# Attention operand preparation moved two chunks ahead on the three-slot ring, with mask loading turned into a stepped task

A Trainium2 kernel in raw Bass, reviewed for correctness before it was run.

## The reference

~~~python
import numpy as np
import jax
import jax.numpy as jnp
def _softmax(x, axis=-1):
    return jax.nn.softmax(x, axis=axis)
def _gelu(x):
    return jax.nn.gelu(x, approximate=True)
def _silu(x):
    return jax.nn.silu(x)
def _sigmoid(x):
    return jax.nn.sigmoid(x)
def _layernorm(x, axis=-1, eps=1e-05):
    m = jnp.mean(x, axis=axis, keepdims=True)
    v = jnp.var(x, axis=axis, keepdims=True)
    return (x - m) / jnp.sqrt(v + eps)
def _scatter_add(tgt, idx, src, axis=0):
    return tgt.at[idx].add(src)
def _segment_sum(src, seg, n):
    return jax.ops.segment_sum(src, seg, n)
kernel_name = 'mk_flamingo_gated_d2_seqx_r8_f777ac'
def setup_inputs(seed: int=0):
    np.random.seed(seed)
    _w = jnp.asarray
    def _rec_inputs():
        import jax
        import jax.numpy as jnp
        _rk = jax.random.key(seed)
        x = -0.0002928 + 1 * jax.random.normal(jax.random.fold_in(_rk, 1), (32, 128, 128), jnp.float32)
        _lenS = 128 - jax.random.randint(jax.random.fold_in(_rk, 7), (32,), 0, max(1, 128 // 4) + 1, jnp.int32)
        _lenS2 = 120 - jax.random.randint(jax.random.fold_in(_rk, 8), (32,), 0, max(1, 120 // 4) + 1, jnp.int32)
        _ctx_1024P = jax.random.normal(jax.random.fold_in(_rk, 11), (32, 16, 128), jnp.float32)
        _ctx_1024c = jax.random.dirichlet(jax.random.fold_in(_rk, 511), 0.3 * jnp.ones((16,), jnp.float32), (32, 120))
        _ctx_1024t = jnp.einsum('bsk,bkd->bsd', _ctx_1024c, _ctx_1024P)
        _ctx_1024t = _ctx_1024t * jax.lax.rsqrt(jnp.mean(jnp.square(_ctx_1024t)) + 1e-12) * 0.953939
        ctx_1024 = -1.39393e-06 + 0.999914 * (_ctx_1024t + 0.3 * jax.random.normal(jax.random.fold_in(_rk, 611), (32, 120, 128), jnp.float32))
        fside_BxSxS2_0 = jax.random.uniform(jax.random.fold_in(_rk, 12), (32, 128, 120), jnp.float32, 0.0, 1)
        _validS = jnp.arange(128)[None, :] < _lenS[:, None]
        _validS2 = jnp.arange(120)[None, :] < _lenS2[:, None]
        _causal = jnp.tril(jnp.ones((128, 128), dtype=bool))
        mask_BxSxS2_ik1 = jnp.where(jnp.broadcast_to(_validS2[:, None, :], (32, 128, 120)), 1, 0).astype(jnp.int32)
        mask_1x1xSxS2_bk1 = jnp.broadcast_to(_validS2[0:1, None, None, :], (1, 1, 128, 120))
        _g = jax.random.normal(jax.random.fold_in(_rk, 9001), (2, 2), jnp.float32)
        _g = jnp.sign(_g) * jnp.maximum(jnp.abs(_g), 1.0) + (_g == 0) * 1.0
        g_xattn = _g[0]
        g_ffn = _g[1]
        return (x, ctx_1024, fside_BxSxS2_0, mask_BxSxS2_ik1, mask_1x1xSxS2_bk1, g_xattn, g_ffn)
    x, ctx_1024, fside_BxSxS2_0, mask_BxSxS2_ik1, mask_1x1xSxS2_bk1, g_xattn, g_ffn = _rec_inputs()
    def _L0_xattn_setup():
        import jax, jax.numpy as jnp
        import numpy as np
        NUM_HEADS = 16
        HIDDEN = 128
        B, S = (2, 256)
        def _split_heads(x, H):
            b, s, d = x.shape
            return x.reshape(b, s, H, d // H).transpose(0, 2, 1, 3)
        key = jax.random.key(seed)
        ks = jax.random.split(key, 14)
        D = HIDDEN
        scale = 1.0 / np.sqrt(D)
        inp = {'query': jax.random.normal(ks[0], (B, S, D), jnp.float32), 'key_in': jax.random.normal(ks[1], (B, S, D), jnp.float32), 'value': jax.random.normal(ks[2], (B, S, D), jnp.float32), 'group_prob': jax.random.uniform(ks[3], (B, S, S), jnp.float32), 'mask': jax.random.randint(ks[4], (B, S, S), 0, 2, jnp.int32), 'wq_k': jax.random.normal(ks[5], (D, D), jnp.float32) * scale, 'wq_b': jnp.zeros((D,), jnp.float32), 'wk_k': jax.random.normal(ks[6], (D, D), jnp.float32) * scale, 'wk_b': jnp.zeros((D,), jnp.float32), 'wv_k': jax.random.normal(ks[7], (D, D), jnp.float32) * scale, 'wv_b': jnp.zeros((D,), jnp.float32), 'wo_k': jax.random.normal(ks[8], (D, D), jnp.float32) * scale, 'wo_b': jnp.zeros((D,), jnp.float32)}
        return inp
    _L0_xattn_all = _L0_xattn_setup()
    _L0_xattn_in = {k: v for k, v in _L0_xattn_all.items() if k in ('wq_k', 'wq_b', 'wk_k', 'wk_b', 'wv_k', 'wv_b', 'wo_k', 'wo_b')}
    del _L0_xattn_all
    def _L0_ffn_setup():
        import math
        import jax, jax.numpy as jnp
        import numpy as np
        B, S, D, H, E, K = (4, 256, 128, 512, 8, 2)
        CAPACITY_RATIO = 1.05
        key = jax.random.key(seed)
        k0, k1, k2, k3 = jax.random.split(key, 4)
        x = jax.random.normal(k0, (B, S, D), jnp.float32)
        Wg = jax.random.normal(k1, (D, E), jnp.float32) * 0.02
        W1 = jax.random.normal(k2, (E, D, H), jnp.float32) * 0.02
        b1 = jnp.zeros((E, H), jnp.float32)
        W2 = jax.random.normal(k3, (E, H, D), jnp.float32) * 0.02
        b2 = jnp.zeros((E, D), jnp.float32)
        return {'x': x, 'Wg': Wg, 'W1': W1, 'b1': b1, 'W2': W2, 'b2': b2}
    _L0_ffn_all = _L0_ffn_setup()
    _L0_ffn_in = {k: v for k, v in _L0_ffn_all.items() if k in ('Wg', 'W1', 'b1', 'W2', 'b2')}
    del _L0_ffn_all
    def _L1_xattn_setup():
        import jax, jax.numpy as jnp
        import numpy as np
        D_MODEL = 128
        NUM_HEADS = 16
        D_K = D_MODEL // NUM_HEADS
        B, S = (2, 256)
        NEG = -1000000000.0
        def _split_heads(x):
            b, s, _ = x.shape
            return x.reshape(b, s, NUM_HEADS, D_K).transpose(0, 2, 1, 3)
        key = jax.random.key(seed)
        ks = jax.random.split(key, 12)
        sc = 1.0 / np.sqrt(D_MODEL)
        inp = {'q': jax.random.normal(ks[0], (B, S, D_MODEL), jnp.float32), 'k': jax.random.normal(ks[1], (B, S, D_MODEL), jnp.float32), 'v': jax.random.normal(ks[2], (B, S, D_MODEL), jnp.float32), 'mask': jnp.triu(jnp.ones((S, S), bool), k=1)[None, None], 'w_q': jax.random.normal(ks[3], (D_MODEL, D_MODEL), jnp.float32) * sc, 'b_q': jnp.zeros((D_MODEL,), jnp.float32), 'w_k': jax.random.normal(ks[4], (D_MODEL, D_MODEL), jnp.float32) * sc, 'b_k': jnp.zeros((D_MODEL,), jnp.float32), 'w_v': jax.random.normal(ks[5], (D_MODEL, D_MODEL), jnp.float32) * sc, 'b_v': jnp.zeros((D_MODEL,), jnp.float32), 'w_o': jax.random.normal(ks[6], (D_MODEL, D_MODEL), jnp.float32) * sc, 'b_o': jnp.zeros((D_MODEL,), jnp.float32)}
        return inp
    _L1_xattn_all = _L1_xattn_setup()
    _L1_xattn_in = {k: v for k, v in _L1_xattn_all.items() if k in ('w_q', 'b_q', 'w_k', 'b_k', 'w_v', 'b_v', 'w_o', 'b_o')}
    del _L1_xattn_all
    def _L1_ffn_setup():
        import jax, jax.numpy as jnp
        import numpy as np
        TOP_K = 2
        EPS = 1e-09
        key = jax.random.key(seed)
        ks = jax.random.split(key, 6)
        B, T, D, H, E = (4, 256, 128, 256, 8)
        x = jax.random.normal(ks[0], (B, T, D), dtype=jnp.float32)
        Wg = jax.random.normal(ks[1], (E, D), dtype=jnp.float32) * 0.02
        W1 = jax.random.normal(ks[2], (E, 2 * H, D), dtype=jnp.float32) * 0.02
        b1 = jax.random.normal(ks[3], (E, 2 * H), dtype=jnp.float32) * 0.02
        Wo = jax.random.normal(ks[4], (D, H), dtype=jnp.float32) * 0.02
        bo = jax.random.normal(ks[5], (D,), dtype=jnp.float32) * 0.02
        return {'x': x, 'Wg': Wg, 'W1': W1, 'b1': b1, 'Wo': Wo, 'bo': bo}
    _L1_ffn_all = _L1_ffn_setup()
    _L1_ffn_in = {k: v for k, v in _L1_ffn_all.items() if k in ('Wg', 'W1', 'b1', 'Wo', 'bo')}
    del _L1_ffn_all
    return {'x': x, 'ctx_1024': ctx_1024, 'fside_BxSxS2_0': fside_BxSxS2_0, 'mask_BxSxS2_ik1': mask_BxSxS2_ik1, 'mask_1x1xSxS2_bk1': mask_1x1xSxS2_bk1, 'g_xattn': g_xattn, 'g_ffn': g_ffn, 'L0_xattn_wq_k': _L0_xattn_in['wq_k'], 'L0_xattn_wq_b': _L0_xattn_in['wq_b'], 'L0_xattn_wk_k': _L0_xattn_in['wk_k'], 'L0_xattn_wk_b': _L0_xattn_in['wk_b'], 'L0_xattn_wv_k': _L0_xattn_in['wv_k'], 'L0_xattn_wv_b': _L0_xattn_in['wv_b'], 'L0_xattn_wo_k': _L0_xattn_in['wo_k'], 'L0_xattn_wo_b': _L0_xattn_in['wo_b'], 'L0_ffn_Wg': _L0_ffn_in['Wg'], 'L0_ffn_W1': _L0_ffn_in['W1'], 'L0_ffn_b1': _L0_ffn_in['b1'], 'L0_ffn_W2': _L0_ffn_in['W2'], 'L0_ffn_b2': _L0_ffn_in['b2'], 'L1_xattn_w_q': _L1_xattn_in['w_q'], 'L1_xattn_b_q': _L1_xattn_in['b_q'], 'L1_xattn_w_k': _L1_xattn_in['w_k'], 'L1_xattn_b_k': _L1_xattn_in['b_k'], 'L1_xattn_w_v': _L1_xattn_in['w_v'], 'L1_xattn_b_v': _L1_xattn_in['b_v'], 'L1_xattn_w_o': _L1_xattn_in['w_o'], 'L1_xattn_b_o': _L1_xattn_in['b_o'], 'L1_ffn_Wg': _L1_ffn_in['Wg'], 'L1_ffn_W1': _L1_ffn_in['W1'], 'L1_ffn_b1': _L1_ffn_in['b1'], 'L1_ffn_Wo': _L1_ffn_in['Wo'], 'L1_ffn_bo': _L1_ffn_in['bo']}
def reference(x, ctx_1024, fside_BxSxS2_0, mask_BxSxS2_ik1, mask_1x1xSxS2_bk1, g_xattn, g_ffn, L0_xattn_wq_k, L0_xattn_wq_b, L0_xattn_wk_k, L0_xattn_wk_b, L0_xattn_wv_k, L0_xattn_wv_b, L0_xattn_wo_k, L0_xattn_wo_b, L0_ffn_Wg, L0_ffn_W1, L0_ffn_b1, L0_ffn_W2, L0_ffn_b2, L1_xattn_w_q, L1_xattn_b_q, L1_xattn_w_k, L1_xattn_b_k, L1_xattn_w_v, L1_xattn_b_v, L1_xattn_w_o, L1_xattn_b_o, L1_ffn_Wg, L1_ffn_W1, L1_ffn_b1, L1_ffn_Wo, L1_ffn_bo):
    import jax
    import jax.numpy as jnp
    def _L0_xattn_ref(query, key_in, value, group_prob, mask, wq_k, wq_b, wk_k, wk_b, wv_k, wv_b, wo_k, wo_b):
        import jax, jax.numpy as jnp
        import numpy as np
        NUM_HEADS = 16
        HIDDEN = 128
        B, S = (2, 256)
        def _split_heads(x, H):
            b, s, d = x.shape
            return x.reshape(b, s, H, d // H).transpose(0, 2, 1, 3)
        H = NUM_HEADS
        dh = query.shape[-1] // H
        q = _split_heads(query @ wq_k + wq_b, H)
        k = _split_heads(key_in @ wk_k + wk_b, H)
        v = _split_heads(value @ wv_k + wv_b, H)
        logits = jnp.einsum('bhqd,bhkd->bhqk', q, k) / jnp.sqrt(jnp.asarray(dh, q.dtype))
        neg = (1.0 - mask.astype(q.dtype)) * -1000000000.0
        logits = logits + neg[:, None, :, :]
        attn = jax.nn.softmax(logits, axis=-1)
        attn = attn * group_prob[:, None, :, :]
        out = jnp.einsum('bhqk,bhkd->bhqd', attn, v)
        out = out.transpose(0, 2, 1, 3).reshape(query.shape[0], -1, H * dh)
        return out @ wo_k + wo_b
    def _L0_ffn_ref(x, Wg, W1, b1, W2, b2):
        import math
        import jax, jax.numpy as jnp
        import numpy as np
        B, S, D, H, E, K = (4, 256, 128, 512, 8, 2)
        CAPACITY_RATIO = 1.05
        b, s, d = x.shape
        e = Wg.shape[1]
        n = b * s
        cap = int(math.ceil(n * K / e * CAPACITY_RATIO))
        xf = x.reshape(n, d)
        probs = jax.nn.softmax(xf @ Wg, axis=-1)
        topv, topi = jax.lax.top_k(probs, K)
        gates = topv / jnp.sum(topv, axis=-1, keepdims=True)
        eidx = topi.reshape(-1)
        oh = jax.nn.one_hot(eidx, e, dtype=jnp.int32)
        pos = jnp.sum(jnp.cumsum(oh, axis=0) * oh, axis=-1) - 1
        keep = pos < cap
        dest = jnp.where(keep, eidx * cap + pos, e * cap)
        xr = jnp.repeat(xf, K, axis=0)
        buf = jnp.zeros((e * cap + 1, d), x.dtype).at[dest].set(xr)
        expert_in = buf[:e * cap].reshape(e, cap, d)
        h = jax.nn.gelu(jnp.einsum('ecd,edh->ech', expert_in, W1) + b1[:, None, :])
        y = jnp.einsum('ech,ehd->ecd', h, W2) + b2[:, None, :]
        yf = jnp.concatenate([y.reshape(e * cap, d), jnp.zeros((1, d), y.dtype)], axis=0)
        gathered = yf[dest]
        w = (gates.reshape(-1) * keep.astype(gates.dtype))[:, None]
        out = (gathered * w).reshape(n, K, d).sum(axis=1).reshape(b, s, d)
        return out
    def _L1_xattn_ref(q, k, v, mask, w_q, b_q, w_k, b_k, w_v, b_v, w_o, b_o):
        import jax, jax.numpy as jnp
        import numpy as np
        D_MODEL = 128
        NUM_HEADS = 16
        D_K = D_MODEL // NUM_HEADS
        B, S = (2, 256)
        NEG = -1000000000.0
        def _split_heads(x):
            b, s, _ = x.shape
            return x.reshape(b, s, NUM_HEADS, D_K).transpose(0, 2, 1, 3)
        qp = _split_heads(q @ w_q.T + b_q)
        kp = _split_heads(k @ w_k.T + b_k)
        vp = _split_heads(v @ w_v.T + b_v)
        scores = jnp.einsum('bhqd,bhkd->bhqk', qp, kp) / jnp.sqrt(jnp.float32(D_K))
        scores = jnp.where(mask, NEG, scores)
        attn = jax.nn.softmax(scores, axis=-1)
        out = jnp.einsum('bhqk,bhkd->bhqd', attn, vp)
        out = out.transpose(0, 2, 1, 3).reshape(q.shape[0], -1, D_MODEL)
        return out @ w_o.T + b_o
    def _L1_ffn_ref(x, Wg, W1, b1, Wo, bo):
        import jax, jax.numpy as jnp
        import numpy as np
        TOP_K = 2
        EPS = 1e-09
        E = Wg.shape[0]
        gate_logits = jnp.einsum('btd,ed->bte', x, Wg)
        gate_scores = jax.nn.softmax(gate_logits, axis=-1)
        topk_val, topk_idx = jax.lax.top_k(gate_scores, TOP_K)
        topk_val = topk_val / (topk_val.sum(axis=-1, keepdims=True) + EPS)
        comb = (jax.nn.one_hot(topk_idx, E, dtype=x.dtype) * topk_val[..., None]).sum(axis=-2)
        out = jnp.zeros_like(x)
        for e in range(E):
            h = jnp.einsum('btd,hd->bth', x, W1[e]) + b1[e]
            a, b = jnp.split(h, 2, axis=-1)
            g = a * jax.nn.sigmoid(b)
            eo = jnp.einsum('bth,dh->btd', g, Wo) + bo
            out = out + eo * comb[..., e:e + 1]
        return out
    x = x + jnp.tanh(g_xattn[0]) * _L0_xattn_ref(_layernorm(x, axis=-1), ctx_1024, ctx_1024, fside_BxSxS2_0, mask_BxSxS2_ik1, L0_xattn_wq_k, L0_xattn_wq_b, L0_xattn_wk_k, L0_xattn_wk_b, L0_xattn_wv_k, L0_xattn_wv_b, L0_xattn_wo_k, L0_xattn_wo_b)
    x = x + jnp.tanh(g_ffn[0]) * _L0_ffn_ref(_layernorm(x, axis=-1), L0_ffn_Wg, L0_ffn_W1, L0_ffn_b1, L0_ffn_W2, L0_ffn_b2)
    x = x + jnp.tanh(g_xattn[1]) * _L1_xattn_ref(_layernorm(x, axis=-1), ctx_1024, ctx_1024, mask_1x1xSxS2_bk1, L1_xattn_w_q, L1_xattn_b_q, L1_xattn_w_k, L1_xattn_b_k, L1_xattn_w_v, L1_xattn_b_v, L1_xattn_w_o, L1_xattn_b_o)
    x = x + jnp.tanh(g_ffn[1]) * _L1_ffn_ref(_layernorm(x, axis=-1), L1_ffn_Wg, L1_ffn_W1, L1_ffn_b1, L1_ffn_Wo, L1_ffn_bo)
    return x
_drawn_inputs = setup_inputs
def setup_inputs(seed=0):
    import zlib
    import numpy as np
    out = dict(_drawn_inputs(seed))
    spreads = {'g_ffn': (-1.0, 0.6),
     'L0_xattn_wq_b': (0.0, 0.8),
     'L0_xattn_wk_b': (0.0, 0.8),
     'L0_xattn_wv_b': (0.0, 0.1),
     'L0_xattn_wo_b': (0.0, 0.1),
     'L0_ffn_b1': (0.0, 0.8),
     'L0_ffn_b2': (0.0, 0.1),
     'L1_xattn_b_q': (0.0, 0.405),
     'L1_xattn_b_k': (0.0, 0.8),
     'L1_xattn_b_v': (0.0, 0.1),
     'L1_xattn_b_o': (0.0, 0.1)}
    factors = {'L1_ffn_Wg': 4.06,
     'L1_ffn_W1': 3.555,
     'L1_ffn_b1': 8.0,
     'L1_ffn_Wo': 3.488,
     'L1_ffn_bo': 3.912}
    for name, (base, spread) in spreads.items():
        noise = np.random.default_rng([zlib.crc32(name.encode()), seed]).standard_normal(out[name].shape)
        drawn = base * np.exp(spread * noise) if base else spread * noise
        out[name] = jnp.asarray(drawn.astype(out[name].dtype))
    for name, factor in factors.items():
        out[name] = (out[name] * factor).astype(out[name].dtype)
    return out
~~~

## The kernel before

This version passed the check below.

Parts that the change does not touch are left out, as marked.

~~~python
from contextlib import ExitStack
import concourse.bass as bass
from concourse import mybir
B, S, S2, D = 32, 128, 120, 128
H = 16
DH = D // H
E = 8
HID0 = 512
HID1 = 256
TOPK = 2
TOKENS = B * S
CAP = -(-TOKENS * TOPK * 105 // (E * 100))
SLOTS = E * CAP
CB = 4
NCH = B // CB
CT = CB * S
CK = CB * S2
RING = 3
PAIRS = H // 2
HALF = 64
Q_SLOTS = (0, 1, 2, 0, 1, 0)
K_SLOTS = (0, 0, 0, 1, 1, 2)
SLOT_ROWS = 6 * DH
SHIFT_ROW = SLOT_ROWS
SPARE = HALF - SLOT_ROWS
EPS_LN = 1e-5
EPS_GATE = 1e-9
SCALE = 1.0 / float(DH) ** 0.5
NEG_ADD = -998244352.0
NEG_SET = -float(2 ** 100)
SKIP = float(2 ** 20)
ALU = mybir.AluOpType
ACT = mybir.ActivationFunctionType
# ... lines 34 to 39 left out
AX_X = mybir.AxisListType.X
# ... lines 41 to 43 left out
class Line:
    def __init__(self):
        self.items = []
    def put(self, emit, after=(), sig=None, by=1):
        self.items.append((emit, tuple(after), sig, by))
        if sig is None:
            return None
        sig.value += by
        return (sig, sig.value)
    def play(self, eng):
        waited = {}
        for emit, after, sig, by in self.items:
            for mark in after:
                if mark is not None and waited.get(id(mark[0]), 0) < mark[1]:
                    eng.wait_ge(mark[0].handle, mark[1])
                    waited[id(mark[0])] = mark[1]
            ins = emit(eng) if emit is not None else None
            if sig is not None:
                ins.then_inc(sig.handle, by)
def flamingo(nc, t, out, scratch):
    top = ExitStack()
    pe, act, dve, pool, sp = Line(), Line(), Line(), Line(), Line()
    signals = {}
    def sig(name):
        if name not in signals:
            signals[name] = Signal(top.enter_context(nc.semaphore(name)))
        return signals[name]
    def sb(stack, name, shape, dt=F32):
        return stack.enter_context(nc.sbuf_tensor(name, shape, dt))
    def load(name, dst, src, after=(), line=None):
        return (line or sp).put(lambda e: e.dma_start(dst, src), after, sig(name), 16)
    def fence():
        marks = [(s, s.value) for s in signals.values() if s.value]
        for line in (pe, act, dve, pool, sp):
            line.put(None, marks)
    x = sb(top, "x_rows", [S, B, D])
# ... lines 80 to 104 left out
    ps = top.enter_context(nc.psum_tensor("psum", [128, 8, 512], F32))
    ps_b = ps.bitcast(BF16) if hasattr(ps, "bitcast") else None
    for name, dst, src in (("ld_w", wq, "wq"), ("ld_w", wk, "wk"), ("ld_w", wv, "wv"), ("ld_w", wo, "wo"),
                           ("ld_w", cols, "cols"), ("ld_w", ident, "ident"), ("ld_w", cbf, "cbf"),
# ... lines 109 to 113 left out
    x_in, ctx_in = [], []
    for c0, c1 in ((0, 1), (1, NCH)):
        for c in range(c0, c1):
            x_in.append(load(f"ld_x{c0}", x[:, c0 * CB:c1 * CB, :], t["x"][:, c0 * CB:c1 * CB, :]) if c == c0 else x_in[-1])
            ctx_in.append(load(f"ld_c{c0}", ctxT[:, c0 * CK:c1 * CK], t["ctxT"][:, c0 * CK:c1 * CK]) if c == c0 else ctx_in[-1])
    act.put(lambda e: e.activation(tg_x[:, :], g_in[:, 0:2], ACT.Tanh), [weights_in], sig("tanh"))
    tanh_done = act.put(lambda e: e.activation(tg_f[:, :], g_in[:, 2:4], ACT.Tanh), (), sig("tanh"))
# ... lines 121 to 128 left out
    MISC = (6, 7)
# ... lines 130 to 134 left out
    def layernorm(who, slot, c, ready):
# ... lines 136 to 169 left out
        yield
    def finish(task):
        for _ in task:
            pass
    def attention(l, bring, after_chunk):
        mem = ExitStack()
        buf = lambda name, shape, dt=F32: sb(mem, f"{name}{l}", shape, dt)
        v_rows = buf("v_rows", [S2, 2, CB, D])
        full = buf("full", [D, 2, CT])
        parts = buf("parts", [D, 2, 3, CT], BF16)
        qop = buf("q_operand", [128, RING, PAIRS, CT], BF16)
        kop = buf("k_operand", [128, RING, PAIRS, 2, CK], BF16)
        neg = buf("neg_rows", [S, 2, CB, S2], BF16)
        negT = buf("neg_cols", [S2, 2, CB, S], BF16)
        shift = buf("shift", [S, 2, H])
        rest = buf("shift_rest", [S, 2, H])
        sparts = buf("shift_parts", [S, 2, 3, H], BF16)
        spT = buf("shift_parts_T", [3 * H, 2, S], BF16)
        expT = buf("exp_T", [S2, 2, H, S])
        vx = buf("v_spread", [S2, 2, 4 * 128])
        onesx = buf("ones_spread", [S2, 4, 32])
        rden = buf("rden", [D, S])
        oT = buf("o_T", [D, 2, S])
        if l == 0:
            m_in = buf("mask_in", [S, CB, S2], I32)
            mT_in = buf("maskT_in", [S2, CB, S], I32)
            gT = buf("group_T", [S2, 2, CB, S])
            expG = buf("exp_G", [S2, 2, H, S])
        else:
            m_in = buf("mask_in", [S, S2], U8)
            mT_in = buf("maskT_in", [S2, S], U8)
        q_dram, k_dram, s_dram = scratch["q"], scratch["k"], scratch["shift"]
        n = lambda name: name
        z = []
        for r in range(RING):
            line = (dve, pool)[r % 2]
            z.append(line.put(lambda e, r=r: e.memset(kop[:, r].rearrange("p a b c -> p (a b c)").bitcast(U32), 0), (), sig(n(f"zero{r % 2}_"))))
        ones_in = []
        for r in range(RING):
            for i in range(2):
                m = load(n("ones_row"), kop[HALF * i + SHIFT_ROW:HALF * i + SHIFT_ROW + 3, r, :, i, :],
                         t["ones"][0:3], [z[r]])
        ones_in = m
        a = pool.put(lambda e: e.memset(vx[:], 0.0), (), sig(n("spread0")))
        a = pool.put(lambda e: e.memset(onesx[:], 0.0), (), sig(n("spread0")))
        for g in range(4):
            spread = pool.put(lambda e, g=g: e.memset(onesx[:, g, 8 * g:8 * g + 8], 1.0), [a], sig(n("spread1")))
        free = {}
        q_ready, k_ready, v_ready, neg_ready, g_ready = {}, {}, {}, {}, {}
        def masks(c):
            k = c % 2
            if l == 1:
                if c == 0:
                    a = load(n("mask"), m_in[:], t["mask1"])
                    a = load(n("mask"), mT_in[:], t["mask1T"])
                    pool.put(lambda e: e.tensor_scalar(neg[:, 0, 0, :], m_in[:], NEG_SET, None, ALU.mult), [a], sig(n("neg")))
                    neg_ready[0] = pool.put(lambda e: e.tensor_scalar(negT[:, 0, 0, :], mT_in[:], NEG_SET, None, ALU.mult), (), sig(n("neg")))
                neg_ready[c] = neg_ready[0]
                return
            sl = slice(c * CB, (c + 1) * CB)
            a = load(n("mask"), m_in[:], t["mask0"][:, sl, :], [free.get("m_in")])
            a = load(n("mask"), mT_in[:], t["mask0T"][:, sl, :], [free.get("m_in")])
            g_ready[c] = load(n(f"group{k}_"), gT[:, k], t["groupT"][:, sl, :], [free.get(("g", k))])
            pool.put(lambda e: e.tensor_scalar(neg[:, k], m_in[:], -NEG_ADD, NEG_ADD, ALU.mult, ALU.add),
                     [a, free.get(("neg", k))], sig(n("neg")))
            neg_ready[c] = free["m_in"] = pool.put(
                lambda e: e.tensor_scalar(negT[:, k], mT_in[:], -NEG_ADD, NEG_ADD, ALU.mult, ALU.add),
                [free.get(("negT", k))], sig(n("neg")))
        def split(k, width, made, dram, slots, name):
            f, p = full[:, k, 0:width], parts[:, k, :, 0:width]
            a = act.put(lambda e: e.copy(p[:, 0, :], f), [made, free.get(("parts", k))], sig(n("part0")))
            yield
            a = pool.put(lambda e: e.tensor_tensor(f, f, p[:, 0, :], ALU.subtract), [a], sig(n("left")))
            yield
            a = act.put(lambda e: e.copy(p[:, 1, :], f), [a], sig(n("part1")))
            yield
            a = pool.put(lambda e: e.tensor_tensor(p[:, 2, :], f, p[:, 1, :], ALU.subtract), [a], sig(n("left")))
            free[("full", k)] = a
            yield
            for slot in slots:
                part = Q_SLOTS[slot] if k == 0 else K_SLOTS[slot]
                w = load(n(f"{name}_out"), dram[:, slot], p[:, part, :], [a])
            free[("parts", k)] = live[("split", k)] = w
        def project(c, which, src, src_ready, w, bias_col, scale, width):
            m, bank = misc_bank()
            k = which
            mm = pe.put(lambda e: e.matmul(bank[:, 0:width], w[:, l, :], src, start=True, stop=True),
                        [src_ready, misc["free"][m], weights_in], sig(n("project")))
            made = misc["free"][m] = act.put(
                lambda e: e.activation(full[:, k, 0:width], bank[:, 0:width], ACT.Identity,
                                       bias=cols[:, bias_col:bias_col + 1], scale=scale), [mm, free.get(("full", k)), cols_done], sig(n("projected")))
            return mm, made
        def prep_q(c):
            yield from bring(c)
            yield from layernorm(0, 0, c, x_ready[c])
            mm, made = project(c, 0, xnT[:, 0, :], ln[("T", 0)], wq, 2 * l, SCALE, CT)
            ln[("T_free", 0)] = mm
            for b in range(CB):
                xb = pool.put(lambda e, b=b: e.tensor_tensor(x[:, c * CB + b, :], x[:, c * CB + b, :], bo[:, l, :], ALU.add),
                              [ln[("norm", 0)], bo_done], sig(n("x_bias")))
            x_biased[c] = xb
            yield
            yield from split(0, CT, made, q_dram[c], range(3), "q")
            w = live[("split", 0)]
            r = c % RING
            for i in range(2):
                of_head = q_dram[c].rearrange("(t i) s d n -> i (s d) t n", i=2)[i]
                for s0, s1, src0 in ((0, 3, 0), (3, 5, 0), (5, 6, 0)):
                    load(n(f"q_in{r}_"), qop[HALF * i + s0 * DH:HALF * i + s1 * DH, r, :, :],
                         of_head[src0 * DH:(src0 + s1 - s0) * DH], [w, free.get(("qop", r))])
                q_ready[c] = load(n(f"q_in{r}_"), qop[HALF * i + SLOT_ROWS:HALF * (i + 1), r, :, :], t["zeros"])
        def prep_k(c):
            mm, made = project(c, 1, ctxT[:, c * CK:(c + 1) * CK], ctx_in[c], wk, 2 * l + 1, 1.0, CK)
            yield
            yield from split(1, CK, made, k_dram[c], range(6), "k")
            w = live[("split", 1)]
            r = c % RING
            for i in range(2):
                of_head = k_dram[c].rearrange("(t i) s d n -> i (s d) t n", i=2)[i]
                k_ready[c] = load(n(f"k_in{r}_"), kop[HALF * i:HALF * i + SLOT_ROWS, r, :, i, :], of_head,
                                  [w, free.get(("qop", r)), ones_in, z[r]])
        def prep_v(c):
            m, bank = misc_bank()
            for b in range(CB):
                mm = pe.put(lambda e, b=b: e.matmul(bank[0:S2, b * D:(b + 1) * D], ctxT[:, (c * CB + b) * S2:(c * CB + b + 1) * S2],
                                                    wv[:, l, :], start=True, stop=True),
                            [misc["free"][m], ctx_in[c]], sig(n("v_project")))
            v_ready[c] = misc["free"][m] = dve.put(
                lambda e: e.tensor_tensor(v_rows[:, c % 2], bank[0:S2, :].rearrange("p (b d) -> p b d", b=CB),
                                          bv[0:S2, l:l + 1, :].broadcast_to([S2, CB, D]), ALU.add),
                [mm, free.get(("v", c % 2))], sig(n("v_rows")))
        BANK_S, BANK_T, BANK_AV = 0, 1, 5
        live = {}
        def scores(i, r):
            c, b = divmod(i, CB)
            k = 0 if l == 1 else c % 2
            bb = 0 if l == 1 else b
            bank = ps[:, BANK_S, 0:4 * S2].rearrange("p (h k) -> p h k", h=4)
            pe.put(lambda e: e.matmul(bank, ident_b, neg[:, k, bb:bb + 1, :].broadcast_to([S, 4, S2]), start=True, stop=False),
                   [free.get("S"), neg_ready[c], q_ready[c], k_ready[c]])
            for u in range(2):
                pt = 2 * r + u
                mm = pe.put(lambda e, u=u, pt=pt: e.matmul(bank[:, 2 * u:2 * u + 2, :], qop[:, c % RING, pt, b * S:(b + 1) * S],
                                                           kop[:, c % RING, pt, :, b * S2:(b + 1) * S2], start=False, stop=(u == 1)),
                            (), sig(n("score")) if u == 1 else None)
            mx = free["S"] = dve.put(lambda e: e.tensor_reduce(shift[:, i % 2, 4 * r:4 * r + 4], bank, AX_X, ALU.max, negate=True),
                                     [mm, free.get(("shift", i % 2))], sig(n("row_max")))
            free[("neg", c % 2)] = mm
            if r == 3:
                live[("scored", i)] = mm
                k2 = i % 2
                sp_ = sparts[:, k2]
                order = lambda a: a.rearrange("p (t i) -> p i t", i=2)
                by_part = sp_.rearrange("p s h -> p (s h)").rearrange("p (i s t) -> p i s t", i=2, s=3)
                to = lambda j: by_part[:, :, j, :]
                a = pool.put(lambda e: e.tensor_scalar(to(0), order(shift[:, k2]), 1.0, None, ALU.mult), [mx, free.get(("sparts", k2))], sig(n("shift_part")))
                a = pool.put(lambda e: e.tensor_tensor(order(rest[:, k2]), order(shift[:, k2]), to(0), ALU.subtract), [a], sig(n("shift_part")))
                a = pool.put(lambda e: e.tensor_scalar(to(1), order(rest[:, k2]), 1.0, None, ALU.mult), [a], sig(n("shift_part")))
                a = pool.put(lambda e: e.tensor_tensor(to(2), order(rest[:, k2]), to(1), ALU.subtract), [a], sig(n("shift_part")))
                free[("shift", k2)] = live[("sparts", i)] = a
        def shift_rows(i):
            c, b = divmod(i, CB)
            k2 = i % 2
            m, bank = misc_bank()
            bank_b = bank[0:3 * H, 0:S // 2].bitcast(BF16)
            tr = free[("sparts", k2)] = pe.put(lambda e: e.transpose(bank_b, sparts[:, k2].rearrange("p s h -> p (s h)"), ident_b),
                                               [live[("sparts", i)], misc["free"][m]], sig(n("shift_T")))
            cp = misc["free"][m] = act.put(lambda e: e.copy(spT[:, k2, :], bank_b), [tr, free.get(("spT", k2))], sig(n("shift_T_out")))
            w = free[("spT", k2)] = load(n(f"shift_out{k2}_"), s_dram[i], spT[:, k2, :], [cp])
            for par in range(2):
                src = s_dram[i][par * 3 * PAIRS:(par + 1) * 3 * PAIRS, :].rearrange("(s t) q -> s t q", s=3)
                live[("shift", i)] = load(n(f"shift_in{i % 4}_"), qop[HALF * par + SHIFT_ROW:HALF * par + SHIFT_ROW + 3, c % RING, :, b * S:(b + 1) * S],
                                          src, [w, live[("scored", i)]])
        def weights(i, p):
            c, b = divmod(i, CB)
            k = 0 if l == 1 else c % 2
            bb = 0 if l == 1 else b
            for half in range(2):
                bank = ps[0:S2, BANK_T + 2 * p + half, :]
# ... lines 349 to 351 left out
                for u in range(4):
                    h = 8 * p + 4 * half + u
                    mm = pe.put(lambda e, bank=bank, u=u, h=h: e.matmul(
                        bank[:, u * S:(u + 1) * S], kop[:, c % RING, h // 2, h % 2, b * S2:(b + 1) * S2],
                        qop[:, c % RING, h // 2, b * S:(b + 1) * S], start=False, stop=(u == 3)),
                        (), sig(n("logit_T")) if half == 1 and u == 3 else None)
            free[("negT", c % 2)] = mm
            free[("qop", c % RING)] = mm
# ... lines 360 to 362 left out
                                          [mm, free.get(("expT", k2))], sig(n("exp")))
            live[("exp", i, p)] = ex
        def gate(i, p):
            if l == 1:
                return
            c, b = divmod(i, CB)
            k2 = i % 2
            for line, name, h0, h1 in ((dve, "gate_v", 8 * p, 8 * p + 6), (pool, "gate_p", 8 * p + 6, 8 * p + 8)):
                live[(name, i, p)] = line.put(lambda e, h0=h0, h1=h1: e.tensor_tensor(
                    expG[:, k2, h0:h1, :], expT[:, k2, h0:h1, :], gT[:, c % 2, b:b + 1, :].broadcast_to([S2, h1 - h0, S]), ALU.mult),
                    [live[("exp", i, p)], g_ready[c], free.get(("expG", k2))], sig(n(name)))
            if b == CB - 1 and p == 1:
                free[("g", c % 2)] = live[("gate_v", i, 1)]
                free[("g2", c % 2)] = live[("gate_p", i, 1)]
        def spread_v(i):
            c, b = divmod(i, CB)
            dst = vx[:, i % 2, :]
            dst = bass.AP(dst.tensor, dst.offset, [list(dst.ap[0]), [128, 4], [40, 4], [1, DH]])
            a = pool.put(lambda e: e.tensor_scalar(dst, v_rows[:, c % 2, b, :].rearrange("p (j g d) -> p j g d", j=4, g=4), 1.0, None, ALU.mult),
                         [v_ready[c], spread, free.get(("vx", i % 2))], sig(n("spread_v")))
            live[("vx", i)] = a
            free[("v", c % 2)] = a
        def out_part(i, g_lo, g_hi, den):
            k2 = i % 2
            src = expT if den or l == 1 else expG
            for g in range(g_lo, g_hi):
                for j in range(4):
                    h = 4 * j + g
                    lhs = onesx[:, g, :] if den else vx[:, k2, h * 32:(h + 1) * 32]
                    dst = ps[32 * j:32 * j + 32, BANK_AV, (S if den else 0):(2 * S if den else S)]
                    after = [live[("exp", i, 0)], live[("exp", i, 1)], live[("vx", i)], free.get("AV")]
                    if not den and l == 0:
                        after += [live[(nm, i, p)] for nm in ("gate_v", "gate_p") for p in range(2)]
                    mm = pe.put(lambda e, lhs=lhs, dst=dst, h=h, g=g: e.matmul(dst, lhs, src[:, k2, h, :],
                                                                         start=(g == 0 and not den), stop=(g == 3),
                                                                         skip_group_check=True),
                                after, sig(n("av")) if (g == 3 and j == 3) else None)
            if den:
                free[("expT", k2)] = mm
                live[("den", i)] = mm
            else:
                free[("vx", k2)] = mm
                free[("expG", k2)] = mm
        def normalise(i):
            a = dve.put(lambda e: e.reciprocal(rden[:], ps[:, BANK_AV, S:2 * S]), [live[("den", i)], free.get("rden")], sig(n("rden")))
            live[("oT", i)] = free["AV"] = free["rden"] = dve.put(
                lambda e: e.tensor_tensor(oT[:, i % 2, :], ps[:, BANK_AV, 0:S], rden[:], ALU.mult),
                [a, free.get(("oT", i % 2))], sig(n("o_T")))
        def out_project(i):
            c, b = divmod(i, CB)
            m, bank = misc_bank()
            mm = free[("oT", i % 2)] = pe.put(lambda e: e.matmul(bank[:, 0:D], oT[:, i % 2, :], wo[:, l, :], start=True, stop=True),
                                              [live[("oT", i)], misc["free"][m]], sig(n("out_project")))
            misc["free"][m] = dve.put(lambda e: e.scalar_tensor_tensor(x[:, i, :], bank[:, 0:D], tg_x[:, l:l + 1], x[:, i, :],
                                                                       ALU.mult, ALU.add),
                                      [mm, x_biased[c]], sig(n("x_new")))
            if b == CB - 1:
                x_done[c] = misc["free"][m]
        x_biased, x_done = {}, {}
        for task in (prep_k(0), prep_q(0)):
            finish(task)
        masks(0)
        prep_v(0)
        LAG_T, LAG_AV = 3, 4
        preps, after = [], []
        def step():
            for task in list(preps):
                if next(task, "end") == "end":
                    preps.remove(task)
            if after and next(after[0], "end") == "end":
                after.pop(0)
        for i in range(B + LAG_AV + 1):
            c, b = divmod(i, CB)
            if b == 0:
                for task in preps:
                    finish(task)
                preps = [prep_k(c + 1), prep_q(c + 1)] if c + 1 < NCH else []
            if 0 <= i - LAG_AV - 1 < B:
                normalise(i - LAG_AV - 1)
            for r in range(4):
                if i < B:
                    scores(i, r)
                if r % 2 == 0 and 0 <= i - LAG_T < B:
                    weights(i - LAG_T, r // 2)
                if r == 0 and 0 <= i - LAG_AV - 1 < B:
                    out_project(i - LAG_AV - 1)
                if r == 1 and 0 <= i - 1 < B:
                    shift_rows(i - 1)
                if r == 1 and 0 <= i - LAG_AV < B:
                    out_part(i - LAG_AV, 0, 4, False)
                if r == 1 and 0 <= i - LAG_T < B:
                    spread_v(i - LAG_T)
                    gate(i - LAG_T, 0)
                if r == 3 and 0 <= i - LAG_AV < B:
                    out_part(i - LAG_AV, 0, 4, True)
                if r == 3 and 0 <= i - LAG_T < B:
                    gate(i - LAG_T, 1)
                if r == 3 and c + 1 < NCH:
                    if b == 2:
                        if l == 0 and ("g2", (c + 1) % 2) in free:
                            sp.put(None, [free[("g2", (c + 1) % 2)]])
                        masks(c + 1)
                    if b == 3:
                        prep_v(c + 1)
                step()
            j = i - LAG_AV - 1
            if j >= 0 and j % CB == CB - 1:
                after.append(after_chunk(j // CB, x_done[j // CB]))
        for task in after:
            finish(task)
        fence()
        mem.close()
        return x_done
    rt = ExitStack()
    lg = sb(rt, "r_logits", [S, CB, E])
    mx8 = sb(rt, "r_top", [S, CB, E])
    ix8 = sb(rt, "r_index", [S, CB, E], U32)
    ixf = sb(rt, "r_index_f", [S, TOPK, CB])
    oh = sb(rt, "r_onehot", [S, TOPK, CB, E])
    oh_b = sb(rt, "r_onehot_sum", [S, CB, E], BF16)
    run_b = sb(rt, "r_running", [S, E], BF16)
    run_f = sb(rt, "r_running_f", [S, E])
    tot_f = sb(rt, "r_chunk_total", [S, E])
    prod = sb(rt, "r_prod", [S, TOPK, CB, E])
    pos = sb(rt, "r_pos", [S, TOPK, CB])
    keep = sb(rt, "r_keep", [S, TOPK, CB])
    dest = sb(rt, "r_dest", [S, TOPK, CB])
    tmp = sb(rt, "r_tmp", [S, TOPK, CB])
    gate_e = sb(rt, "r_gate", [S, 3, CB])
    run0 = dve.put(lambda e: e.memset(run_b[:], 0.0), (), sig("r_run"))
    run0 = dve.put(lambda e: e.memset(run_f[:], 0.0), (), sig("r_run"))
    R = {}
    def zero_slots():
        flat = scratch["xe"].rearrange("n d -> (n d)")
        for at in range(0, SLOTS * D, 128 * 1024):
            k = min(1024, (SLOTS * D - at) // 128)
            R["zero"] = load("zero_slots", flat[at:at + k * 128].rearrange("(p n) -> p n", p=128), t["zero_rows"][:, 0:k])
    def choose(l):
        m, bank = misc_bank()
        for b in range(CB):
            mm = pe.put(lambda e, b=b: e.matmul(bank[:, b * E:(b + 1) * E], xnT[:, 1, b * S:(b + 1) * S], wg[:, l, :], start=True, stop=True),
                        [ln[("T", 1)], misc["free"][m]], sig("r_mm"))
        ln[("T_free", 1)] = mm
        a = misc["free"][m] = dve.put(lambda e: e.tensor_copy(lg[:], bank[:, 0:CB * E].rearrange("p (b e) -> p b e", b=CB)), [mm, R.get("lg")], sig("r_v"))
        yield
        for b in range(CB):
            a2 = dve.put(lambda e, b=b: e.max(mx8[:, b, :], lg[:, b, :]), [a, R.get("gate")], sig("r_v"))
        R["top"] = a2
        for b in range(CB):
            a = dve.put(lambda e, b=b: e.max_index(ix8[:, b, :], mx8[:, b, :], lg[:, b, :]), [a2], sig("r_v"))
        yield
        a = dve.put(lambda e: e.tensor_copy(ixf[:], ix8[:, :, 0:TOPK].rearrange("p b k -> p k b")), [a], sig("r_v"))
        for j in range(TOPK):
            R["hot"] = dve.put(lambda e, j=j: e.tensor_tensor(oh[:, j], iota8[:].rearrange("p (o e) -> p o e", o=1).broadcast_to([S, CB, E]),
                                                              ixf[:, j, :].rearrange("p (b o) -> p b o", o=1).broadcast_to([S, CB, E]), ALU.is_equal),
                               [a, weights_in], sig("r_v"))
    def route(c, x_done):
        slot = 1 + c % 2
        yield from layernorm(1, slot, c, x_done)
        yield from choose(0)
        V = lambda fn, after: dve.put(fn, after, sig("r_v"))
        a = V(lambda e: e.tensor_tensor(gate_e[:, 0, :], mx8[:, :, 1], mx8[:, :, 0], ALU.subtract), [R["top"]])
        ex = act.put(lambda e: e.activation(gate_e[:, 1, :], gate_e[:, 0, :], ACT.Exp), [a], sig("r_exp"))
# ... lines 526 to 528 left out
        for b in range(CB):
            srcs = [(tri_b, oh_b[:, b, :])] + [(ones_b, oh_b[:, j, :]) for j in range(b)] + [(ones_b, run_b[:, :])]
            for s_, (lhs, rhs) in enumerate(srcs):
                mm = pe.put(lambda e, lhs=lhs, rhs=rhs, b=b, s_=s_, n_=len(srcs): e.matmul(
                    bank[:, b * E:(b + 1) * E], lhs, rhs, start=(s_ == 0), stop=(s_ == n_ - 1)),
                    [hot, run0, misc["free"][m]] + ([R["run"]] if "run" in R else []), sig("r_mm"))
        for j in range(TOPK):
            a = V(lambda e, j=j: e.tensor_tensor(prod[:, j], oh[:, j], bank[:, 0:CB * E].rearrange("p (b e) -> p b e", b=CB), ALU.mult), [mm, hot])
# ... lines 537 to 545 left out
        yield
        sl = slice(c * CB, (c + 1) * CB)
        V(lambda e: e.tensor_scalar(slot_get[:, :, sl], dest[:], float(SLOTS - 1), None, ALU.min), [a])
        a = V(lambda e: e.tensor_scalar(tmp[:], keep[:], -SKIP, SKIP, ALU.mult, ALU.add), [a])
        R["run"] = V(lambda e: e.tensor_copy(run_b[:], run_f[:]), [t1, mm])
        g = V(lambda e: e.tensor_tensor(gate_e[:, 1, :], gate_e[:, 1, :], gate_e[:, 0, :], ALU.mult), [g])
        put = V(lambda e: e.tensor_tensor(slot_put[:, :, sl], dest[:], tmp[:], ALU.add), [a])
        a = V(lambda e: e.tensor_scalar(tmp[:], keep[:], tg_f[:, 0:1], None, ALU.mult), [put])
        for j in range(TOPK):
            R["w"] = V(lambda e, j=j: e.tensor_tensor(slot_w[:, j, sl], gate_e[:, j, :], tmp[:, j, :], ALU.mult), [a, g])
        R["gate"] = R["lg"] = R["w"]
        yield
# ... lines 558 to 582 left out
    GW = 3 * 128
# ... lines 584 to 592 left out
    for e_ in range(E):
        if e_ in (0, 1):
            hi = 1 if e_ == 0 else E
            load(f"ld_e{e_}", w1[:, e_:hi], t["w1"][:, e_:hi])
            load(f"ld_e{e_}", w2[:, e_:hi], t["w2"][:, e_:hi])
        w_in[e_] = (sig(f"ld_e{min(e_, 1)}"), 32)
    jobs = [(e_, a, w) for e_ in range(E) for a, w in groups]
    F = {}
    H_BANKS, T_BANKS, Y_BANKS = (0, 1, 2, 3), (4, 5), (6, 7)
    def fetch(n):
        e_, a, w = jobs[n]
        base = e_ * CAP + a
        full_, part_ = divmod(w, 128)
        after = [F.get(("xe", n % 3))] + R["all"]
        if full_:
            F[("in", n)] = load(f"xe_in{n % 3}", xe[:, n % 3, 0:full_, :], scratch["xe"][base:base + full_ * 128, :].rearrange("(s p) d -> p s d", p=128), after)
        if part_:
            F[("in", n)] = load(f"xe_in{n % 3}", xe[0:part_, n % 3, full_, :], scratch["xe"][base + full_ * 128:base + w, :], after)
    def turn(n):
        e_, a, w = jobs[n]
# ... lines 613 to 637 left out
    def down(n):
        e_, a, w = jobs[n]
        bank = ps[:, Y_BANKS[n % 2], :]
        for s_ in range(-(-w // 128)):
            r_ = min(128, w - 128 * s_)
            for q in range(NC0):
                mm = pe.put(lambda e, s_=s_, r_=r_, q=q: e.matmul(bank[0:r_, s_ * D:(s_ + 1) * D], hT[:, n % 2, q, s_ * 128:s_ * 128 + r_], w2[:, e_, q, :],
                                                                  start=(q == 0), stop=(q == NC0 - 1)),
                            [F[("h", n)], F.get(("Y", n % 2))], sig("e_down") if q == NC0 - 1 else None)
        F[("hfree", n % 2)] = mm
        base = e_ * CAP + a
# ... lines 649 to 663 left out
    NJ = len(jobs)
# ... lines 665 to 668 left out
    for n in range(NJ):
        if n % len(groups) == 0 and n // len(groups) + 1 < E:
            split_w1(n // len(groups) + 1)
        if n + 2 < NJ:
# ... lines 673 to 683 left out
    got = sb(feed_mem, "got_rows", [128, 4, TOPK, D])
    xh = sb(feed_mem, "xn_T_high", [D, NCH, CT], F32R)
    xl = sb(feed_mem, "xn_T_low", [D, NCH, CT], F32R)
    vbo = sb(feed_mem, "bo_rows1", [S, D])
    comb = sb(feed_mem, "comb", [S, CB, E])
    cw = sb(feed_mem, "comb_work", [S, 5, CB, E])
    csum = sb(feed_mem, "comb_sum", [S, 4, CB])
    cparts = sb(feed_mem, "comb_parts", [S, CB, 3, E], BF16)
    cT = sb(feed_mem, "comb_T", [3 * E, NCH, CT], BF16)
    vbo_in = load("ld_bo1", vbo[:], t["f1_bo"].partition_broadcast(S))
    tb = dve.put(lambda e: e.tensor_scalar(vbo[:], vbo[:], tg_f[:, 1:2], None, ALU.mult), [vbo_in], sig("f_bo"))
# ... lines 695 to 711 left out
    G = {}
    def weigh(c, x_done):
# ... lines 714 to 716 left out
        V = lambda fn, after: dve.put(fn, after, sig("c_v"))
# ... lines 718 to 770 left out
    A_BANKS, B_BANKS, C_BANKS = (0, 1), (2, 3), (4, 5)
    outs = []
    units = [0]
    def up1(bank, c, e_, col, after):
        w = slice(col, col + 128)
        pe.put(lambda e: e.matmul(bank, vh[:, e_, w], xh[:, c, :], start=True, stop=False), after)
        pe.put(lambda e: e.matmul(bank, vh[:, e_, w], xl[:, c, :], start=False, stop=False))
        return pe.put(lambda e: e.matmul(bank, vl[:, e_, w], xh[:, c, :], start=False, stop=True), (), sig("f_up"))
    def experts1(c):
        for e_ in range(E):
            if c == 0 and e_ + 2 < E:
                split_weights(e_ + 2)
            u3 = (c * E + e_) % 3
# ... lines 784 to 787 left out
            for hc in range(2):
# ... lines 789 to 798 left out
                if e_ == 0:
                    wm = G[("ga", s3)] = G[("acc", hc)] = dve.put(lambda e, u3=u3, s3=s3, hc=hc: e.tensor_tensor(acc[:, c % 2, hc, :], ga[:, s3, :], cb_sb[:, u3, :], ALU.mult),
                                                                  [gm, cbm, G.get(("accfree", c % 2))], sig("f_weighted"))
                else:
                    wm = G[("ga", s3)] = dve.put(lambda e, u3=u3, s3=s3: e.tensor_tensor(gw[:, s3, :], ga[:, s3, :], cb_sb[:, u3, :], ALU.mult),
                                                 [gm, cbm, G.get(("gw", s3))], sig("f_weighted"))
                    G[("gw", s3)] = G[("acc", hc)] = pool.put(lambda e, s3=s3, hc=hc: e.tensor_tensor(acc[:, c % 2, hc, :], acc[:, c % 2, hc, :], gw[:, s3, :], ALU.add),
                                                              [wm, G[("acc", hc)]], sig("f_sum"))
                G[("cb", u3)] = wm
            if e_ == 1 and c > 0:
                down1(c - 1, G[("sum", c - 1)])
        G[("sum", c)] = [G[("acc", 0)], G[("acc", 1)]]
    def down1(c, summed):
# ... lines 812 to 818 left out
        fin = misc["free"][m] = dve.put(lambda e: e.scalar_tensor_tensor(xs, bank.rearrange("p (b d) -> p b d", b=CB), tg_f[:, 1:2], xs, ALU.mult, ALU.add),
                                        [mo, G[("x_b", c)]], sig("f_x"))
        outs.append(load("out", out[:, c * CB:(c + 1) * CB, :], xs, [fin]))
    split_weights(0)
    split_weights(1)
    for c in range(NCH):
        experts1(c)
    down1(NCH - 1, G[("sum", NCH - 1)])
    sp.put(None, [outs[-1]])
    fence()
    with nc.Block() as block:
# ... lines 830 to 832 left out
        block.gpsimd(pool.play)
        block.sync(sp.play)
    mem.close()
    feed_mem.close()
    rt.close()
    top.close()
def kernel(**inputs):
# ... lines 840 to 844 left out
    c = np.ascontiguousarray
    bf = mb.dt.np(mb.dt.bfloat16) if hasattr(mb.dt, "np") else None
    import ml_dtypes
    bf = ml_dtypes.bfloat16
# ... lines 849 to 853 left out
    arrays = {
        "x": c(a["x"].transpose(1, 0, 2)),
        "ctxT": c(a["ctx_1024"].reshape(B * S2, D).T),
        "groupT": c(a["fside_BxSxS2_0"].transpose(2, 0, 1)),
        "mask0": c(a["mask_BxSxS2_ik1"].transpose(1, 0, 2)),
        "mask0T": c(a["mask_BxSxS2_ik1"].transpose(2, 0, 1)),
# ... lines 860 to 880 left out
        "iota8": c(np.tile(np.arange(E), (128, 1))).astype(f),
# ... lines 882 to 887 left out
    t = {k: nc.dram_tensor(f"in_{k}", v.shape, mb.dt.from_np(v.dtype), kind="ExternalInput").ap() for k, v in arrays.items()}
    out = nc.dram_tensor("out_x", (S, B, D), F32, kind="ExternalOutput").ap()
    scratch = {
        "q": nc.dram_tensor("scratch_q", (NCH, H, 3, DH, CT), BF16, kind="Internal").ap(),
        "k": nc.dram_tensor("scratch_k", (NCH, H, 6, DH, CK), BF16, kind="Internal").ap(),
        "shift": nc.dram_tensor("scratch_shift", (B, 3 * H, S), BF16, kind="Internal").ap(),
        "xe": nc.dram_tensor("scratch_xe", (SLOTS, D), F32, kind="Internal").ap(),
        "y": nc.dram_tensor("scratch_y", (SLOTS, D), F32, kind="Internal").ap(),
# ... lines 896 to 900 left out
~~~

## The change

The change prepares the query and key operands of a chunk two chunks before they are scored, so that the round trip through DRAM is hidden behind a whole chunk of attention work. Chunks 0 and 1 are prepared before the main loop, and each chunk start then launches the preparation of chunk c+2 into the three-slot ring. Mask loading becomes a generator that joins the task list at b == 2. It delays the group load until the gates of the older chunk have been emitted, and the `g2` mark added to that load's own waits replaces the explicit wait on the sync queue. An extra yield separates the DRAM writes of the split parts from the reads that bring them back.

~~~diff
--- before.py
+++ after.py
@@ -228,9 +228,11 @@
                 return
             sl = slice(c * CB, (c + 1) * CB)
             a = load(n("mask"), m_in[:], t["mask0"][:, sl, :], [free.get("m_in")])
             a = load(n("mask"), mT_in[:], t["mask0T"][:, sl, :], [free.get("m_in")])
-            g_ready[c] = load(n(f"group{k}_"), gT[:, k], t["groupT"][:, sl, :], [free.get(("g", k))])
+            for _ in range(3):
+                yield
+            g_ready[c] = load(n(f"group{k}_"), gT[:, k], t["groupT"][:, sl, :], [free.get(("g", k)), free.get(("g2", k))])
             pool.put(lambda e: e.tensor_scalar(neg[:, k], m_in[:], -NEG_ADD, NEG_ADD, ALU.mult, ALU.add),
                      [a, free.get(("neg", k))], sig(n("neg")))
             neg_ready[c] = free["m_in"] = pool.put(
                 lambda e: e.tensor_scalar(negT[:, k], mT_in[:], -NEG_ADD, NEG_ADD, ALU.mult, ALU.add),
@@ -270,8 +272,9 @@
             x_biased[c] = xb
             yield
             yield from split(0, CT, made, q_dram[c], range(3), "q")
             w = live[("split", 0)]
+            yield
             r = c % RING
             for i in range(2):
                 of_head = q_dram[c].rearrange("(t i) s d n -> i (s d) t n", i=2)[i]
                 for s0, s1, src0 in ((0, 3, 0), (3, 5, 0), (5, 6, 0)):
@@ -282,8 +285,9 @@
             mm, made = project(c, 1, ctxT[:, c * CK:(c + 1) * CK], ctx_in[c], wk, 2 * l + 1, 1.0, CK)
             yield
             yield from split(1, CK, made, k_dram[c], range(6), "k")
             w = live[("split", 1)]
+            yield
             r = c % RING
             for i in range(2):
                 of_head = k_dram[c].rearrange("(t i) s d n -> i (s d) t n", i=2)[i]
                 k_ready[c] = load(n(f"k_in{r}_"), kop[HALF * i:HALF * i + SLOT_ROWS, r, :, i, :], of_head,
@@ -418,14 +422,13 @@
                                       [mm, x_biased[c]], sig(n("x_new")))
             if b == CB - 1:
                 x_done[c] = misc["free"][m]
         x_biased, x_done = {}, {}
-        for task in (prep_k(0), prep_q(0)):
+        LAG_T, LAG_AV = 3, 4
+        for task in (prep_k(0), prep_q(0), masks(0)):
             finish(task)
-        masks(0)
         prep_v(0)
-        LAG_T, LAG_AV = 3, 4
-        preps, after = [], []
+        preps, after = [prep_k(1), prep_q(1)], []
         def step():
             for task in list(preps):
                 if next(task, "end") == "end":
                     preps.remove(task)
@@ -435,9 +438,11 @@
             c, b = divmod(i, CB)
             if b == 0:
                 for task in preps:
                     finish(task)
-                preps = [prep_k(c + 1), prep_q(c + 1)] if c + 1 < NCH else []
+                preps = [prep_k(c + 2), prep_q(c + 2)] if c + 2 < NCH else []
+            if b == 2 and c + 1 < NCH:
+                preps.append(masks(c + 1))
             if 0 <= i - LAG_AV - 1 < B:
                 normalise(i - LAG_AV - 1)
             for r in range(4):
                 if i < B:
@@ -456,15 +461,10 @@
                 if r == 3 and 0 <= i - LAG_AV < B:
                     out_part(i - LAG_AV, 0, 4, True)
                 if r == 3 and 0 <= i - LAG_T < B:
                     gate(i - LAG_T, 1)
-                if r == 3 and c + 1 < NCH:
-                    if b == 2:
-                        if l == 0 and ("g2", (c + 1) % 2) in free:
-                            sp.put(None, [free[("g2", (c + 1) % 2)]])
-                        masks(c + 1)
-                    if b == 3:
-                        prep_v(c + 1)
+                if r == 3 and b == 3 and c + 1 < NCH:
+                    prep_v(c + 1)
                 step()
             j = i - LAG_AV - 1
             if j >= 0 and j % CB == CB - 1:
                 after.append(after_chunk(j // CB, x_done[j // CB]))
~~~

## The check

The check is the build for the chip, then a run in the instruction-level simulator with its race detector on. The run must end, and the outputs must be finite and agree with the reference within bounds. The ways it can end:

A. it passes
B. a data race: two accesses to the same memory (SBUF, PSUM or DRAM) that nothing orders, a PSUM bank conflict among them
C. a semaphore race: a wait that different increments can meet, or an increment or clear that is not ordered with a wait and can change what the wait sees
D. deadlock or hang: instructions wait on each other for ever, whether the build finds the cycle, the simulator stops, or the run times out
E. NaN or inf turns up in an output or on the way
F. wrong values: finite, but they differ from the reference by more than the check allows
G. a read of memory that was never written or still holds another tile's data, or an access out of bounds
H. the build refuses the kernel: no space, an operand or instruction that the hardware rules do not allow, or a check of the builder such as low-precision accumulation
I. the chip stops the program with an error

## The review, before the run

**Ring slots of `kop` and `qop` (highest risk).** `RING` is 3 and the slot is `c % RING`. The old code prepared c+1 during chunk c. That is the slot of chunk c-2, whose last reader was long past. The new code prepares c+2 during chunk c, which is the slot of chunk c-1. That chunk is not finished, because `weights(i - LAG_T, r // 2)` runs three units late. At i = 4c, 4c+1 and 4c+2 it handles b = 1, 2 and 3 of chunk c-1. The last reads of the slot are therefore emitted at i = 4c+2, r = 0 and r = 2.

The only guard on the refill is `free.get(("qop", r))`, evaluated when the load is emitted. It covers only `weights` calls already emitted, so the emission trip matters. `step()` runs once per r, four times per unit. Counting `prep_k(c+2)` from i = 4c, r = 0:
- Call 1 emits the projection.
- Calls 2 to 5 emit the four split stages.
- Call 6 emits the `k_out` loads and stops at the new `yield`.
- Call 7 emits the two `k_in` loads. Call 7 is i = 4c+1, r = 2.

At that moment the mark is the matmul of `weights(4c-2, 1)`. `weights(4c-1, 0)` and `weights(4c-1, 1)` are not yet emitted. They read `kop[:, c % RING, h // 2, h % 2, b * S2:(b + 1) * S2]` with b = 3. The load writes rows 0–47 and 64–111 of the slot for all `CK` columns, the b = 3 block included.

The first case is c = 1: `prep_k(3)` refills slot 0 at i = 5, r = 2, and `weights(3, ·)` reads slot 0 at i = 6.

Nothing else orders the pair:
- Marks point only at work already emitted, so the load cannot wait for `weights(4c-1)`.
- On the PE side, `k_ready` is waited on only in `scores`, for the chunk being scored.
- The shift load awaited by `weights(4c-1)` was emitted at i = 4c, r = 1, ahead of the refill, so queue order does not help.

A DMA write and a PE read of the same SBUF bytes are unordered. If the DMA lands first, item 4c-1 gets logits from the keys of chunk c+2 against its own shift. The values would then be wrong and might overflow in the exponential.

**`qop` refill.** `prep_q` has the same 6 yields plus those of `bring` and `layernorm`, which are not shown. It is safe only if its loads fall on call 11 or later. This does not rescue `kop`.

**Masks: safe.** The task is appended at b == 2, and its fourth call is b = 2, r = 3. `gate(4c-1, 1)` was emitted just before it, so both `g` and `g2` marks of the same parity exist. `neg` and `negT` are also free by then: the last `weights` call of that parity is at r = 2. `m_in` is guarded by `free["m_in"]`. In layer 1 the generator returns at its first call, and `neg_ready[c]` is set.

**Readiness keys: safe.** `finish` at b == 0 of chunk c completes the preparation of c+1 before `scores` needs it. Chunk 1 is finished at i = 0. `c + 2 < NCH` stops the launches at c = 5.

**Split buffers: safe.** `full` and `parts` keep their marks, and one preparation pair ends before the next begins. `w` is read from `live` before the new yield, so it cannot be replaced.

**Semaphore counts: safe.** `k_in`, `q_in` and `mask` still wait for the last cumulative value, in multiples of 16.

**Deadlock: none seen.** Every wait names earlier-emitted work, and each line plays in order.

**PSUM, shapes, dtypes, numerics:** untouched.

**Least trust:** the `k_in` loads in `prep_k`, guarded by a `free` mark that is one `weights` item too old.

Chances: A 6%, B 84%, C 2%, D 2%, E 1%, F 4%, G 0.5%, H 0.5%, I 0%.
Forecast: B.

## The result

The version failed with a data race.

~~~text
RaceCondition: Single-core race (core 0)
WRITE(k_operand0) without proper synchronization with prior op READ(k_operand0) which is PE instruction #239, but this WRITE is only synchronized with PE instructions through #215. The current op is SDMA packets on HWDGE queue of SP (qSPDynamicHW) engines 0,1,2,3,4,5,6,7,8,9,10,11,12,13,14,15 (#115 on engine 0).
Prior Instruction I-370 :  PE Matmult out=[dt.float32@psum_set+512:[[4096, 120], [1, 128]]] in=[dt.bfloat16@q_operand0_set+384:[[12288, 128], [1, 128]], dt.bfloat16@k_operand0_set+360:[[23040, 128], [1, 120]]] start_tensor_calc=False stop_tensor_calc=False tile_size=(128, 128) tile_position=(0, 0) 
Current Instruction I-16433 :  SP DMACopy wait:S[logit_T]>=6 out=[dt.bfloat16@k_operand0_set:[[23040, 48], [960, 8], [1, 480]]] in=[dt.bfloat16@scratch_k_set+1105920:[[480, 48], [46080, 8], [1, 480]]] queue=qSPDynamicHW mode=Copy oob_is_err=True cce_op=AluOpType.bypass single_packet=False ant_dge_precooked=True  update:S[k_in0_]+=16
~~~

## The repair

A later version passed the same check. Against the failing version:

~~~diff
--- before.py
+++ after.py
@@ -246,18 +246,22 @@
             a = act.put(lambda e: e.copy(p[:, 1, :], f), [a], sig(n("part1")))
             yield
             a = pool.put(lambda e: e.tensor_tensor(p[:, 2, :], f, p[:, 1, :], ALU.subtract), [a], sig(n("left")))
             free[("full", k)] = a
             yield
             for slot in slots:
                 part = Q_SLOTS[slot] if k == 0 else K_SLOTS[slot]
                 w = load(n(f"{name}_out"), dram[:, slot], p[:, part, :], [a])
             free[("parts", k)] = live[("split", k)] = w
+        def ring_free(c):
+            yield
+            while c >= RING and ("exp", (c - RING + 1) * CB - 1, 1) not in live:
+                yield
         def project(c, which, src, src_ready, w, bias_col, scale, width):
             m, bank = misc_bank()
             k = which
             mm = pe.put(lambda e: e.matmul(bank[:, 0:width], w[:, l, :], src, start=True, stop=True),
                         [src_ready, misc["free"][m], weights_in], sig(n("project")))
             made = misc["free"][m] = act.put(
                 lambda e: e.activation(full[:, k, 0:width], bank[:, 0:width], ACT.Identity,
                                        bias=cols[:, bias_col:bias_col + 1], scale=scale), [mm, free.get(("full", k)), cols_done], sig(n("projected")))
             return mm, made
@@ -267,32 +271,32 @@
             mm, made = project(c, 0, xnT[:, 0, :], ln[("T", 0)], wq, 2 * l, SCALE, CT)
             ln[("T_free", 0)] = mm
             for b in range(CB):
                 xb = pool.put(lambda e, b=b: e.tensor_tensor(x[:, c * CB + b, :], x[:, c * CB + b, :], bo[:, l, :], ALU.add),
                               [ln[("norm", 0)], bo_done], sig(n("x_bias")))
             x_biased[c] = xb
             yield
             yield from split(0, CT, made, q_dram[c], range(3), "q")
             w = live[("split", 0)]
-            yield
+            yield from ring_free(c)
             r = c % RING
             for i in range(2):
                 of_head = q_dram[c].rearrange("(t i) s d n -> i (s d) t n", i=2)[i]
                 for s0, s1, src0 in ((0, 3, 0), (3, 5, 0), (5, 6, 0)):
                     load(n(f"q_in{r}_"), qop[HALF * i + s0 * DH:HALF * i + s1 * DH, r, :, :],
                          of_head[src0 * DH:(src0 + s1 - s0) * DH], [w, free.get(("qop", r))])
                 q_ready[c] = load(n(f"q_in{r}_"), qop[HALF * i + SLOT_ROWS:HALF * (i + 1), r, :, :], t["zeros"])
         def prep_k(c):
             mm, made = project(c, 1, ctxT[:, c * CK:(c + 1) * CK], ctx_in[c], wk, 2 * l + 1, 1.0, CK)
             yield
             yield from split(1, CK, made, k_dram[c], range(6), "k")
             w = live[("split", 1)]
-            yield
+            yield from ring_free(c)
             r = c % RING
             for i in range(2):
                 of_head = k_dram[c].rearrange("(t i) s d n -> i (s d) t n", i=2)[i]
                 k_ready[c] = load(n(f"k_in{r}_"), kop[HALF * i:HALF * i + SLOT_ROWS, r, :, i, :], of_head,
                                   [w, free.get(("qop", r)), ones_in, z[r]])
         def prep_v(c):
             m, bank = misc_bank()
             for b in range(CB):
                 mm = pe.put(lambda e, b=b: e.matmul(bank[0:S2, b * D:(b + 1) * D], ctxT[:, (c * CB + b) * S2:(c * CB + b + 1) * S2],
~~~

## Which parts matter

Each of these was run through the same check:

- only the part of the repair at lines 255 to 255 (from `def project(c, which, src, src_ready, w, bias_col, scale, width):`) of the failing version: failed with a data race, as before
- the repair without its part at lines 276 to 276 (from `yield`) of the failing version: passed the check
- the repair without its part at lines 289 to 289 (from `yield`) of the failing version: failed with a data race, as before

## Why

**What the tool names.** The write is the first `k_in` load of `prep_k(3)`, which the printed access patterns show.
- Its source offset is 1105920. One chunk of `scratch_k` is 16 × 6 × 8 × 480 = 368640 elements, so this is chunk 3.
- Its destination starts at offset 0 of `k_operand0`: layer 0, ring slot 0, partition 0, which is `i = 0` of the loop. Slot 0 is 3 % `RING`.

The read is the first key matmul of `weights(3, 0)`.
- Its key offset is 360 = 3 × 120, and its query offset is 384 = 3 × 128. Both mean slot 0, pair 0, b = 3, and the key offset also means head 0; that is, item 3 of chunk 0.
- Its output starts at PSUM element 512, which is bank 1, `BANK_T` with `p` and `half` 0.

**How the load came to wait for too little.** `preps = [prep_k(c + 2), prep_q(c + 2)]` starts `prep_k(3)` at i = 4, when c = 1. `step()` runs four times per item.
1. Call 1 emits the projection.
2. Calls 2 to 5 emit the stages of `split`.
3. Call 6 emits the `k_out` loads and stops at the added `yield`.
4. Call 7, at i = 5, r = 2, emits the `k_in` loads.

`free.get(("qop", r))` is evaluated at that emission. The last value stored there comes from `weights(2, 1)`, emitted just before in the same r. `logit_T` rises once per `weights` call, and items 0, 1 and 2 make six calls. That is exactly the printed `wait:S[logit_T]>=6`.

`LAG_T` is 3, so `weights(3, 0)` and `weights(3, 1)` are emitted at i = 6. They read the slot that the load overwrites, and no wait joins the two.

The tool's gap of 24 PE instructions fits this: three from `scores(5, 3)`, sixteen from `out_part(1, 0, 4, True)`, three from `scores(6, 0)`, one seed matmul, then the read. The seed matmul is assumed from left-out lines, and so is that `prep_q(3)` emits no PE work in between.

The version before launched c + 1 during chunk c. That is the slot of chunk c - 2, whose last `weights` call lay two items before chunk c began. Looking ahead by two chunks on three slots removed that slack.

**The repair.** `ring_free(c)` keeps the generator yielding while `("exp", (c - RING + 1) * CB - 1, 1) not in live`. For c = 3 the key is item 3, p = 1, which `weights(3, 1)` sets at i = 6, r = 2. The load is then emitted when `free[("qop", 0)]` holds that call's mark, a count of 8 by arithmetic. PE plays in order, so the mark also covers `weights(3, 0)`.

This is a cure: the load gains a real semaphore wait on the slot's last reader. The loop cannot hang `finish`. Chunks below `RING` skip it, and for later chunks the key is set before the next b == 0.

**Which parts matter.** The runs decide.
- The definition of `ring_free` alone still races, since nothing calls it.
- Without the call in `prep_k` the race remains, so the definition and that call are the cure.
- Without the call in `prep_q` the check passes. The query loads must therefore already come late enough. By the emission rule that means call 11 or later, which depends on the left-out yields of `bring` and `layernorm`. That call makes the safety explicit.

The repair leaves the `masks` generator and its `g`/`g2` marks as they were, and they play no part. The added `yield` is not the cause either: without it the loads would be emitted one call earlier, with no newer mark (not run).

**Not settled.** The tool printed one pair. The same arithmetic predicts the race for chunks 4 to 7 and in layer 1 (not run). Nothing shows whether any value would have come out wrong, or at which call `prep_q` emits its loads.

## On a chip

Yes, it could do harm: the load may overwrite the keys of chunk 0, b = 3 before the PE has read them, so item 3 would get weights made wholly or partly from another chunk's keys, and nothing in the printed code would report it. The code gives no wait between the two, and the Trainium skill's architecture page says that engines run independently and that unsynchronised access to the same memory is a real hazard. How often the DMA would win on a chip is shown by nothing here.

## The review in hindsight

The forecast was right, and so was the place. The deciding step was to count the generator's calls against the loop: "Call 7 is i = 4c+1, r = 2", and then to ask what `free.get(("qop", r))` held at that emission: "the mark is the matmul of `weights(4c-2, 1)`".

Its first case, `prep_k(3)` against `weights(3, ·)` on slot 0, is the pair that the tool prints. The wait of 6 on `logit_T` is the mark it named.

It also separated the two operands. It said that `prep_q` is safe only if its loads fall on call 11 or later, and it left that open because the yields of `bring` and `layernorm` are left out. The run of the repair without its `prep_q` part passed, which agrees with the safe side of that condition.

The places it closed as safe (masks, split buffers, readiness keys, semaphore counts) are all kept in the version that passed. No real flaw is visible.

## What to carry to other kernels

When a change prepares ring operands further ahead, count for each slot the trip at which the refill is emitted and the trip at which the last lagged reader of the old contents is emitted. With three slots, a look-ahead of two chunks and readers three items behind, the refill can come first. A guard looked up in a table at emission covers at most the readers emitted so far, so a refill under such a guard must be emitted after the last reader, and it must still be ordered behind that reader, as by a wait on a mark that covers it. Here, holding the emission back until that reader was recorded, so that the load waits on its mark, removed the race. Do this count separately for each operand, since two loads that share one guard may be emitted at different calls.
